# A change to a kernel

A Trainium2 kernel in raw Bass. Each change is traced through the code before it is run; then its result is given, and at the end why.

## The inputs

The reference program's inputs, by name, type and shape:

~~~text
x: float32 [4, 128, 512]
ctx_1024: float32 [4, 2048, 512]
L0_xattn_cos: float32 [2048, 32]
L0_xattn_sin: float32 [2048, 32]
L0_xattn_ln_lat_g: float32 [512]
L0_xattn_ln_lat_b: float32 [512]
L0_xattn_ln_ctx_g: float32 [512]
L0_xattn_ln_ctx_b: float32 [512]
L0_xattn_Wq: float32 [512, 1024]
L0_xattn_Wkv: float32 [512, 2048]
L0_xattn_Wo: float32 [1024, 512]
L0_xattn_bo: float32 [512]
L0_attn_qkv_w: float32 [512, 1536]
L0_attn_qkv_b: float32 [1536]
L0_attn_proj_w: float32 [512, 512]
L0_attn_proj_b: float32 [512]
L0_ffn_router_w: float32 [512, 8]
L0_ffn_sg: float32 [512, 512]
L0_ffn_su: float32 [512, 512]
L0_ffn_sd: float32 [512, 512]
L0_ffn_wg: float32 [8, 512, 512]
L0_ffn_wu: float32 [8, 512, 512]
L0_ffn_wd: float32 [8, 512, 512]
~~~

## The kernel

This version passes the check below. Parts that the changes do not touch are left out, as marked.

~~~python
from contextlib import ExitStack
import concourse.bass as bass
from concourse import mybir
from concourse.alu_op_type import AluOpType as ALU
# ... lines 5 to 10 stand in the diff
BATCH = 4
QUERIES = 128
CTX = 2048
DIM = 512
KT = DIM // P
EPS = 1e-5
HEADS = 16
DHEAD = 64
# ... lines 19 to 31 left out
LHEADS = 16
LD = DIM // LHEADS
# ... lines 34 to 40 stand in the diff
def wait(eng, sem, value):
    if isinstance(value, int) and value <= 0:
        return
    eng.wait_ge(sem, value)
def context_rows(nc, ctx, d, keep):
    def sb(name, shape, dt=F32):
        return ctx.enter_context(nc.sbuf_tensor(name, shape, dt))
    def sem(name):
        return ctx.enter_context(nc.semaphore(name))
# ... lines 50 to 95 left out
        tr = nc.tensor.transpose(r["ps_tr"][:, k, :], r["row_in"][:, slot, k * P:(k + 1) * P], r["ident"][:])
# ... lines 97 to 110 left out
    cols = slice(slot * P, (slot + 1) * P)
# ... lines 112 to 119 left out
        def sb(name, shape, dt=F32):
            return ctx.enter_context(nc.sbuf_tensor(name, shape, dt))
        def sem(name):
            return ctx.enter_context(nc.semaphore(name))
# ... lines 124 to 133 left out
        ones = sb("ones", [P, ROW_TILES, HEADS, 1])
# ... lines 135 to 140 left out
        raw_landed = [sem(f"a_raw_landed{i}") for i in range(2)]
        raw_hi = sem("a_raw_hi")
        raw_lo = sem("a_raw_lo")
        const_ready = sem("a_const_ready")
# ... lines 145 to 163 left out
        block = ctx.enter_context(nc.Block())
# ... lines 165 to 240 left out
            def link(ins):
                chain[0] += 1
                ins.then_inc(dve_step, 1)
                dve.wait_ge(dve_step, chain[0])
# ... lines 245 to 292 left out
        def _(pe):
            pe.wait_ge(const_ready, 4)
            for b in range(BATCH):
                pe.wait_ge(norm_ready, BATCH + b + 1)
                for t in range(KT):
                    tr = nc.tensor.transpose(ps[:, b, t * P:(t + 1) * P], x_in[:, b, t * P:(t + 1) * P], keep["ident"][:])
                tr.then_inc(tr_ready, 1)
            pe.wait_ge(lat_ready, BATCH)
            pe.wait_ge(wq_landed, 16)
            for m in range(PAIRS):
                if m >= 7:
                    pe.wait_ge(q_lo, m - 6)
                for t in range(KT):
                    mm = nc.tensor.matmul(ps[:, q_bank(m), :], wq[:, t, m * P:(m + 1) * P], lat_t[:, t, :],
                                          start=(t == 0), stop=(t == KT - 1))
                mm.then_inc(q_ready, 1)
                if m < ROW_TILES:
                    transpose_row_tile(nc, rows, pe, m, m)
def attend(nc, d, keep, rows):
    with ExitStack() as ctx:
        def sb(name, shape, dt=F32):
            return ctx.enter_context(nc.sbuf_tensor(name, shape, dt))
        def psum(name, shape):
            return ctx.enter_context(nc.psum_tensor(name, shape, F32))
        def sem(name):
            return ctx.enter_context(nc.semaphore(name))
# ... lines 319 to 370 left out
        def run(eng, step):
            for t in range(STEPS):
                step(0, t)
            with eng.Fori(0, BATCH - 1) as b:
                for t in range(STEPS, STEPS + BSTEPS):
                    step(b, t)
            for t in range(STEPS, BSTEPS + VALUE_LAG + 2):
                step(BATCH - 1, t)
# ... lines 379 to 398 left out
        block = ctx.enter_context(nc.Block())
# ... lines 400 to 424 left out
                                     rows["source"][b * ROWS_OF_BATCH + tile]).then_inc(rows["row_landed"][slot], 16)
# ... lines 426 to 625 left out
        def _(pe):
# ... lines 627 to 679 left out
            def weigh(b, pair):
                if exists(b, pair):
# ... lines 682 to 687 left out
                    for j in range(2):
                        wait(pe, p_lo_ready, b * (2 * BSTEPS) + (2 * pair + j + 1))
                        for i in range(ROW_TILES):
# ... lines 691 to 695 left out
                            mm = nc.tensor.matmul(sums[:, j, :], v_hi[:, i, 2 * m + j, :], p_parts[:, 1, j, cols],
# ... lines 697 to 711 left out
def mix(nc, d, keep):
    with ExitStack() as ctx:
        def sb(name, shape, dt=F32):
            return ctx.enter_context(nc.sbuf_tensor(name, shape, dt))
        def sem(name):
            return ctx.enter_context(nc.semaphore(name))
        x3, xt_hi, xt_lo = (keep[n] for n in ("x3", "xt_hi", "xt_lo"))
        ident, wo, routed = keep["ident"], keep["wo"], keep["routed"]
# ... lines 720 to 723 left out
        x_res = sb("x_res", [P, BATCH, DIM])
        qkv_hi = [keep["gate_hi"]] + [sb(f"qkv_hi{j}", [P, KT, DIM], F32R)[:] for j in (1, 2)]
        qkv_lo = [keep["gate_lo"]] + [sb(f"qkv_lo{j}", [P, KT, DIM], F32R)[:] for j in (1, 2)]
# ... lines 727 to 733 stand in the diff
        var_eps = sb("c_var_eps", [P, BATCH])
        rstd = sb("c_rstd", [P, BATCH])
# ... lines 736 to 750 left out
        qkv_landed = [sem(f"c_qkv_landed{j}") for j in range(3)]
        qkv_hi_ready = sem("c_qkv_hi_ready")
        qkv_lo_ready = sem("c_qkv_lo_ready")
        proj_landed = sem("c_proj_landed")
        const_ready = sem("c_const_ready")
        attn_turned = sem("c_attn_turned")
        attn_t_ready = [sem(f"c_attn_t_ready{i}") for i in range(2)]
        wo_done = sem("c_wo_done")
# ... lines 759 to 783 left out
        def tiles(name):
            return d[name].rearrange("(t p) n -> p t n", p=P)
        products = [(0, 0), (0, 1), (0, 2), (1, 0), (1, 1), (1, 2), (2, 0), (2, 1), (3, 0), (3, 1), (2, 2), (3, 2)]
        until_keys = {i: n + 1 for n, (i, j) in enumerate(products) if j == 1}
        block = ctx.enter_context(nc.Block())
        @block.sync
        def _(sp):
            sp.dma_start(late[:], d["attn_scratch"][2]).then_inc(late_landed, 16)
            sp.dma_start(x_res[:], d["x"].rearrange("b n d -> n b d")).then_inc(x_landed, 16)
            sp.dma_start(bo, rows_of("bo", DIM)).then_inc(small_landed, 16)
            sp.dma_start(qkv_b[:], rows_of("qkv_b", 3 * DIM)).then_inc(small_landed, 16)
# ... lines 795 to 805 stand in the diff
            nc.gpsimd.memset(half[:], 0.5).then_inc(const_ready, 1)
            for e in range(EXPERTS):
                number = nc.gpsimd.memset(keep["numbers"][:, e:e + 1], float(e))
            number.then_inc(const_ready, 1)
            pool.wait_ge(const_ready, 3)
# ... lines 811 to 816 stand in the diff
                                        ALU.pow).then_inc(rstd_ready, 1)
            for i, b in enumerate(batch_of):
                powers(i, b)
            for i, b in enumerate(batch_of):
                pool.wait_ge(sums_ready, i + 1)
                nc.gpsimd.tensor_tensor(norms[:, b, :], sums[:, b, :], half[:, b, :], ALU.pow).then_inc(roots_ready, 1)
            for b in range(BATCH):
                powers(BATCH + b, b)
        @block.scalar
        def _(act):
# ... lines 827 to 840 stand in the diff
            for i, b in enumerate(batch_of):
                act.wait_ge(qkv_ready, until_keys[i])
                nc.scalar.activation(squares[b], qkv[:, b, 0:2 * DIM], ACT.Square).then_inc(squares_ready, 1)
# ... lines 844 to 851 left out
            for b in range(BATCH):
                act.wait_ge(x_turned, BATCH + b + 1)
                cols = slice(b * P, (b + 1) * P)
# ... lines 855 to 857 left out
        def _(dve):
            chain = [0]
            def link(ins):
                chain[0] += 1
                ins.then_inc(dve_step, 1)
                dve.wait_ge(dve_step, chain[0])
            def variance(source, b):
                link(nc.vector.bn_stats(stats[:, b, :], source[:, b, :]))
                link(nc.vector.bn_aggr(mean_var[:, b, :], stats[:, b, :]))
                nc.vector.tensor_scalar(var_eps[:, b:b + 1], mean_var[:, b, 1:2], EPS, None, ALU.add).then_inc(var_ready, 1)
            def normalise(source, n, b):
                dve.wait_ge(rstd_ready, n + 1)
# ... lines 870 to 878 stand in the diff
                                      ps[:, 2 * i, :].rearrange("p (t n) -> p t n", n=P)).then_inc(attn_t_ready[0], 1)
            dve.wait_ge(x_landed, 16)
            dve.wait_ge(small_landed, 16 * 4)
            for b in range(BATCH):
                add = nc.vector.tensor_tensor(x_res[:, b, :], x_res[:, b, :], bo, ALU.add)
            link(add)
            def rows_low(i):
                b = batch_of[i]
                cols = slice(b * P, (b + 1) * P)
                dve.wait_ge(hi_ready, i + 1)
                nc.vector.tensor_tensor(xt_lo[:, :, cols], ps[:, 4 + b, :].rearrange("p (t n) -> p t n", n=P),
                                        xt_hi[:, :, cols].bitcast(F32), ALU.subtract).then_inc(lo_ready, 1)
            for i, b in enumerate(batch_of):
                dve.wait_ge(wo_done, i + 1)
                link(nc.vector.tensor_tensor(x_res[:, b, :], ps[:, b, :], x_res[:, b, :], ALU.add))
# ... lines 894 to 900 stand in the diff
                rows_low(i)
            def unit(i):
# ... lines 903 to 908 left out
                nc.vector.tensor_tensor(heads, heads, scale, ALU.mult).then_inc(unit_ready, 1)
            for n, (i, j) in enumerate(products):
                b = batch_of[i]
                dve.wait_ge(qkv_done, n + 1)
                nc.vector.tensor_tensor(qkv[:, b, j * DIM:(j + 1) * DIM], ps[:, n % 8, :],
                                        qkv_b[:, j * DIM:(j + 1) * DIM], ALU.add).then_inc(qkv_ready, 1)
                if j == 1:
                    dve.wait_ge(squares_ready, i + 1)
                    nc.vector.tensor_reduce(sums[:, b, :], squares[b].rearrange("p (h e) -> p h e", e=LD), AX_X,
                                            ALU.add).then_inc(sums_ready, 1)
# ... lines 919 to 927 left out
            for b in range(BATCH):
                add = nc.vector.tensor_tensor(x_res[:, b, :], x_res[:, b, :], proj_b, ALU.add)
# ... lines 930 to 948 left out
        def _(pe):
            def turn(out_bank, source, done):
                for t in range(KT):
                    tr = nc.tensor.transpose(ps[:, out_bank, t * P:(t + 1) * P], source[:, t * P:(t + 1) * P], ident[:])
                tr.then_inc(done, 1)
# ... lines 954 to 985 left out
            for i, b in enumerate(batch_of):
                pe.wait_ge(unit_ready, i + 1)
                turn(4 + b, qkv[:, b, 0:DIM], q_turned)
                for g in range(KT):
                    k = qkv[:, b, DIM + g * P:DIM + (g + 1) * P]
                    v = qkv[:, b, 2 * DIM + g * P:2 * DIM + (g + 1) * P]
                    mm = nc.tensor.matmul(ps[:, b, g * P:(g + 1) * P], k, v, start=True, stop=True)
                mm.then_inc(kv_done, 1)
            for i, b in enumerate(batch_of):
                pe.wait_ge(kv_ready, i + 1)
                pe.wait_ge(q_t_ready, i + 1)
                for g in range(KT):
                    mm = nc.tensor.matmul(ps[:, b, g * P:(g + 1) * P], kv[:, g, b * P:(b + 1) * P],
# ... lines 999 to 1001 left out
            for b in range(BATCH):
                pe.wait_ge(out_t_ready, b + 2 if b < BATCH - 1 else BATCH)
                for t in range(KT):
                    mm = nc.tensor.matmul(ps[:, 4 + b, :], out_t[:, t, b * P:(b + 1) * P], proj_w[:, t, :],
                                          start=(t == 0), stop=(t == KT - 1))
                mm.then_inc(proj_done, 1)
# ... lines 1008 to 1010 left out
            for b in range(BATCH):
                pe.wait_ge(x_t_ready, b + 1)
                for t in range(KT):
                    mm = nc.tensor.matmul(ps[:, 4, b * EXPERTS:(b + 1) * EXPERTS], x_t[:, t, b * P:(b + 1) * P],
                                          router_w[:, t, :], start=(t == 0), stop=(t == KT - 1))
            mm.then_inc(logits_done, 1)
def experts(nc, d, keep):
    with ExitStack() as ctx:
        def sb(name, shape, dt=F32):
# ... lines 1020 to 1097 stand in the diff
            def link(ins):
# ... lines 1099 to 1195 stand in the diff
            return ctx.enter_context(nc.sbuf_tensor(name, shape, dt))
        def sem(name):
            return ctx.enter_context(nc.semaphore(name))
        keep = {"ident": sb("ident", [P, P]), "minus_half": sb("minus_half", [P, 8])}
# ... lines 1200 to 1224 left out
        keep["x3"] = sb("x3", [P, BATCH, DIM])
        keep["xt_hi"] = sb("xt_hi", [P, KT, TOKENS], F32R)
# ... lines 1227 to 1237 stand in the diff
    import numpy as np
    import concourse.bacc as bacc
    from concourse.bass_utils import run_bass_kernel_spmd
# ... lines 1241 to 1246 stand in the diff
        "x": a["x"],
        "ctx": a["ctx_1024"],
# ... lines 1249 to 1257 left out
        "wo": a["L0_xattn_Wo"],
        "bo": a["L0_xattn_bo"],
        "qkv_w": a["L0_attn_qkv_w"],
        "qkv_b": a["L0_attn_qkv_b"],
# ... lines 1262 to 1270 stand in the diff
    for name, value in arrays.items():
        value = np.ascontiguousarray(value)
        feed[f"in_{name}"] = value
        d[name] = nc.dram_tensor(f"in_{name}", value.shape, mybir.dt.from_np(value.dtype), kind="ExternalInput").ap()
# ... lines 1275 to 1278 left out
~~~

## The check

Each version is built for the chip and then run in the instruction-level simulator with its race detector on. The run must end, and the outputs must be finite and agree with the reference within bounds. A version can fail by a data race, a semaphore race, a deadlock, NaN or inf, wrong values, a read of memory that it has not written, or a refusal by the build. The simulator fills memory that was never written with NaN and refuses most reads of bytes that still belong to an earlier tile. The race detector takes semaphore waits and drains, with what follows from them, as order. Queue order serves between TensorE's matmuls and transposes, except in the row-tile case below; on another engine it does not order a compute instruction's write after an earlier compute instruction's read, whatever the distance. It also counts as data races, when nothing orders them, two engines on one PSUM bank and 32-partition quadrant, reads included; two matmuls from different row tiles of one tiling mode into one bank and quadrant; and two Pool instructions in which different Q7 cores both read or both write the same 16 partitions, the cores being counted from each operand's start partition. A wait on an engine's compute instruction covers its earlier compute instructions. Most reads of SBUF or PSUM bytes last written under another tensor's name are refused, padding included.

## Change 1, to the kernel above

~~~diff
--- before.py
+++ after.py
@@ -5,6 +5,7 @@
 F32 = mybir.dt.float32
 F32R = mybir.dt.float32r
 U32 = mybir.dt.uint32
+I32 = mybir.dt.int32
 ACT = mybir.ActivationFunctionType
 AX_X = mybir.AxisListType.X
 P = 128
@@ -34,7 +35,8 @@
 NORM_EPS = 1e-12
 GROUP = P // LD
 EXPERTS = 8
-ALL_EXPERTS = EXPERTS + 1
+EXTRAS = 7
+BLOCKS = EXPERTS + EXTRAS
 GATE, UP, DOWN = range(3)
 WEIGHTS = ("gate", "up", "down")
 TOKENS = BATCH * QUERIES
@@ -727,7 +729,8 @@
         qkv_b = sb("qkv_b", [P, 3 * DIM])
         proj_w = sb("proj_w", [P, KT, DIM])
         router_w = sb("router_w", [P, KT, EXPERTS])
-        x_norm = sb("x_norm", [P, BATCH, DIM])
+        x_norm = keep["x_norm"]
+        zeros = sb("zeros", [P, DIM])
         qkv = sb("qkv", [P, BATCH, 3 * DIM])
         stats = sb("c_stats", [P, BATCH, 6])
         mean_var = sb("c_mean_var", [P, BATCH, 2])
@@ -795,11 +798,17 @@
             sp.dma_start(proj_b, rows_of("proj_b", DIM)).then_inc(small_landed, 16)
             sp.dma_start(router_w[:], tiles("router_w")).then_inc(small_landed, 16)
             for j in range(3):
-                sp.dma_start(keep["raw"][j][:], tiles("qkv_w")[:, :, j * DIM:(j + 1) * DIM]).then_inc(qkv_landed[j], 16)
+                sp.dma_start(keep["split_raw"][j], tiles("qkv_w")[:, :, j * DIM:(j + 1) * DIM]).then_inc(qkv_landed[j], 16)
             sp.dma_start(proj_w[:], tiles("proj_w")).then_inc(proj_landed, 16)
             for w in (GATE, UP, DOWN):
                 sp.wait_ge(qkv_lo_ready, w + 1)
-                sp.dma_start(keep["raw"][w][:], d[WEIGHTS[w]][0].rearrange("(t p) n -> p t n", p=P)).then_inc(keep["raw_landed"][w], 16)
+                sp.dma_start(keep["split_raw"][w], d[WEIGHTS[w]][0]).then_inc(keep["split_landed"][w], 16)
+            sp.wait_ge(wo_done, BATCH)
+            sp.dma_start(keep["split_raw"][3], d["gate"][1]).then_inc(keep["split_landed"][3], 16)
+            sp.dma_start(keep["down_room"], d["down"][1]).then_inc(keep["down_landed"][0], 16)
+            sp.wait_ge(const_ready, 3 + GROUP + 1)
+            sp.dma_start(d["row_scratch"].rearrange("(j p) n -> p j n", p=P),
+                         zeros[:].unsqueeze(1).to_broadcast([P, BLOCKS, DIM])).then_inc(keep["rows_zeroed"], 16)
         @block.gpsimd
         def _(pool):
             nc.gpsimd.memset(block_mask[:], 0.0).then_inc(const_ready, 1)
@@ -811,6 +820,17 @@
             for g in range(GROUP):
                 nc.gpsimd.memset(block_mask[g * LD:(g + 1) * LD, g * LD:(g + 1) * LD], 1.0).then_inc(const_ready, 1)
                 pool.wait_ge(const_ready, 3 + g + 1)
+            nc.gpsimd.memset(zeros[:], 0.0).then_inc(const_ready, 1)
+            for e in range(EXPERTS):
+                nc.gpsimd.memset(keep["starts"][:, e:e + 1], float(e * P))
+                nc.gpsimd.memset(keep["extra_at"][:, e:e + 1], float((EXPERTS - 1 - e) * P))
+            for s in range(EXTRAS):
+                nc.gpsimd.memset(keep["slots"][:, s:s + 1], float(s))
+            nc.gpsimd.memset(keep["all_ones"][:], 1.0)
+            nc.gpsimd.memset(keep["below"][:], 1.0).then_inc(const_ready, 1)
+            pool.wait_ge(const_ready, 3 + GROUP + 2)
+            nc.gpsimd.affine_select(out=keep["below"][:], in_=keep["below"][:], compare_op=ALU.is_gt, fill=0.0,
+                                    base=0, pattern=[[1, P]], channel_multiplier=-1).then_inc(const_ready, 1)
             def powers(n, b):
                 pool.wait_ge(var_ready, n + 1)
                 nc.gpsimd.tensor_tensor(rstd[:, b:b + 1], var_eps[:, b:b + 1], keep["minus_half"][:, 0:1],
@@ -827,14 +847,14 @@
             def turned(out, bank, done):
                 nc.scalar.activation(out, ps[:, bank, :].rearrange("p (t n) -> p t n", n=P), ACT.Copy).then_inc(done, 1)
             def split_high(w):
-                act.wait_ge(keep["raw_landed"][w], 16)
-                nc.scalar.activation(keep["gate_hi"], keep["raw"][w][:], ACT.Copy).then_inc(keep["raw_hi"][w], 1)
+                act.wait_ge(keep["split_landed"][w], 16)
+                nc.scalar.activation(keep["gate_hi"], keep["split_raw"][w], ACT.Copy).then_inc(keep["split_hi"], 1)
             for i, b in enumerate(batch_of):
                 act.wait_ge(attn_turned, 2 * i + 2)
                 turned(attn_t[:, KT:2 * KT, b * P:(b + 1) * P], 2 * i + 1, attn_t_ready[1])
             for j in range(3):
                 act.wait_ge(qkv_landed[j], 16)
-                nc.scalar.activation(qkv_hi[j], keep["raw"][j][:], ACT.Copy).then_inc(qkv_hi_ready, 1)
+                nc.scalar.activation(qkv_hi[j], keep["split_raw"][j], ACT.Copy).then_inc(qkv_hi_ready, 1)
             for i, b in enumerate(batch_of):
                 act.wait_ge(x_turned, i + 1)
                 turned(xt_hi[:, :, b * P:(b + 1) * P], 4 + b, hi_ready)
@@ -870,9 +890,9 @@
                 nc.vector.tensor_scalar(x_norm[:, b, :], source[:, b, :], mean_var[:, b, 0:1],
                                         rstd[:, b:b + 1], ALU.subtract, ALU.mult).then_inc(norm_ready, 1)
             def split_low(w):
-                dve.wait_ge(keep["raw_hi"][w], 1)
-                nc.vector.tensor_tensor(keep["gate_lo"], keep["raw"][w][:], keep["gate_hi"].bitcast(F32),
-                                        ALU.subtract).then_inc(keep["raw_lo"][w], 1)
+                dve.wait_ge(keep["split_hi"], 1)
+                nc.vector.tensor_tensor(keep["gate_lo"], keep["split_raw"][w], keep["gate_hi"].bitcast(F32),
+                                        ALU.subtract).then_inc(keep["split_lo"], 1)
             for i, b in enumerate(batch_of):
                 dve.wait_ge(attn_turned, 2 * i + 1)
                 nc.vector.tensor_copy(attn_t[:, 0:KT, b * P:(b + 1) * P],
@@ -894,7 +914,7 @@
                 variance(x_res, b)
                 if i < 3:
                     dve.wait_ge(qkv_hi_ready, i + 1)
-                    nc.vector.tensor_tensor(qkv_lo[i], keep["raw"][i][:], qkv_hi[i].bitcast(F32),
+                    nc.vector.tensor_tensor(qkv_lo[i], keep["split_raw"][i], qkv_hi[i].bitcast(F32),
                                             ALU.subtract).then_inc(qkv_lo_ready, 1)
                 normalise(x_res, i, b)
             for i in range(BATCH):
@@ -1020,78 +1040,187 @@
             return ctx.enter_context(nc.sbuf_tensor(name, shape, dt))
         def sem(name):
             return ctx.enter_context(nc.semaphore(name))
-        x3, xt_hi, xt_lo, routed = (keep[n] for n in ("x3", "xt_hi", "xt_lo", "routed"))
-        raw = keep["raw"]
-        w_hi = [keep["gate_hi"]] + [sb(f"{n}_hi", [P, KT, DIM], F32R)[:] for n in ("up", "down")]
-        w_lo = [keep["gate_lo"]] + [sb(f"{n}_lo", [P, KT, DIM], F32R)[:] for n in ("up", "down")]
+        x3, xt_hi, xt_lo, routed, x_norm = (keep[n] for n in ("x3", "xt_hi", "xt_lo", "routed", "x_norm"))
+        numbers, slots, starts, extra_at, below, ones = (keep[n] for n in ("numbers", "slots", "starts", "extra_at", "below", "all_ones"))
+        raw, down = keep["split_raw"], [keep["down_room"]] + [sb(f"down{i}", [P, KT, DIM])[:] for i in range(2)]
+        w_hi = [keep["gate_hi"]] + [sb(f"w_hi{i}", [P, KT, DIM], F32R)[:] for i in range(1, 4)]
+        w_lo = [keep["gate_lo"]] + [sb(f"w_lo{i}", [P, KT, DIM], F32R)[:] for i in range(1, 4)]
         silu = sb("silu", [P, 2, TOKENS])
         hidden = sb("hidden", [P, 2, TOKENS])
         h_hi = sb("h_hi", [P, KT, TOKENS], F32R)
         h_lo = sb("h_lo", [P, KT, TOKENS], F32R)
         y = sb("y", [P, BATCH, DIM])
+        rows = sb("e_rows", [P, 3, DIM])
+        rt_hi = sb("rt_hi", [P, 2, KT, P], F32R)
+        rt_lo = sb("rt_lo", [P, 2, KT, P], F32R)
+        ht = sb("ht", [P, 2, KT, P])
+        y_out = sb("y_out", [P, 2, DIM])
         total = sb("total", [P, BATCH])
         top = sb("top", [P, BATCH, 8])
         top_at = sb("top_at", [P, BATCH, 8], U32)
         top_atf = sb("top_atf", [P, BATCH, 8])
-        share = sb("share", [P, 2, BATCH, EXPERTS])
-        weight = sb("weight", [P, BATCH])
+        chosen = sb("chosen", [P, 2, BATCH, EXPERTS])
+        before = sb("before", [P, BATCH + 1, EXPERTS])
+        both = sb("both", [P, BATCH, EXPERTS])
+        extra = sb("extra", [P, 4, EXPERTS + 4])
+        count = sb("count", [P, 2, EXPERTS])
+        place = sb("place", [P, BATCH, EXPERTS])
+        spread = sb("spread", [P, 2, BATCH, EXPERTS])
+        pos_f = sb("pos_f", [P, 2, BATCH])
+        pos = sb("pos", [P, 2, BATCH], I32)
+        past = sb("past", [P, EXTRAS, EXPERTS])
+        owner_f = sb("owner_f", [P, EXTRAS])
+        owner = sb("owner", [P, EXTRAS], I32)
         ps_gate = ctx.enter_context(nc.psum_tensor("ps_gate", [P, 2, 512], F32))
         ps_up = ctx.enter_context(nc.psum_tensor("ps_up", [P, 2, 512], F32))
         ps_y = ctx.enter_context(nc.psum_tensor("ps_y", [P, BATCH, 512], F32))
-        raw_landed, raw_hi, raw_lo = keep["raw_landed"], keep["raw_hi"], keep["raw_lo"]
+        ps_rows = ps_gate[:, 1, :].rearrange("p (t n) -> p t n", n=P)
+        ps_turn = ps_up[:, 1, :].rearrange("p (t n) -> p t n", n=P)
+        ranks = ps_y[:, 0, 0:BATCH * EXPERTS].rearrange("p (b e) -> p b e", e=EXPERTS)
+        counts = ps_y[:, 0, BATCH * EXPERTS:(BATCH + 1) * EXPERTS]
+        gathered = [h_hi[:].bitcast(F32), h_lo[:].bitcast(F32)]
+        raw_landed, split_hi, split_lo = keep["split_landed"], keep["split_hi"], keep["split_lo"]
+        down_landed = keep["down_landed"]
         gate_up_done = sem("gate_up_done")
         silu_ready = sem("silu_ready")
         hidden_ready = sem("hidden_ready")
         h_hi_ready = sem("h_hi_ready")
         h_lo_ready = sem("h_lo_ready")
-        down_done = sem("down_done")
+        shared_done = sem("shared_done")
         exp_ready = sem("exp_ready")
         router_step = sem("router_step")
-        weight_ready = sem("weight_ready")
+        before_ready = sem("before_ready")
+        ranks_done = sem("ranks_done")
+        pos_ready = sem("pos_ready")
+        owner_ready = sem("owner_ready")
+        scattered = sem("scattered")
+        rows_landed = [sem(f"rows_landed{i}") for i in range(3)]
+        rows_turned = sem("rows_turned")
+        rt_hi_ready = sem("rt_hi_ready")
+        rt_lo_ready = sem("rt_lo_ready")
+        gate_done = sem("gate_done")
+        up_done = sem("up_done")
+        e_silu_ready = sem("e_silu_ready")
+        e_hidden_ready = sem("e_hidden_ready")
+        h_turned = sem("h_turned")
+        ht_ready = sem("ht_ready")
+        e_down_done = sem("e_down_done")
+        y_copied = sem("y_copied")
+        e_stored = [sem(f"e_stored{i}") for i in range(2)]
+        fetched = [sem(f"fetched{b}") for b in range(BATCH)]
         y_added = sem("y_added")
+        out_ready = sem("out_ready")
+        first_added = sem("first_added")
         y_stored = sem("y_stored")
-        def run(eng, expert):
-            expert(0, first=True, last=False)
-            with eng.Fori(1, ALL_EXPERTS - 1) as e:
-                expert(e, first=False, last=False)
-            expert(ALL_EXPERTS - 1, first=False, last=True)
+        def unit_of(j, w):
+            return 3 + 2 * j + w
         block = ctx.enter_context(nc.Block())
         @block.sync
         def _(sp):
-            def expert(e, first, last):
-                if not first:
-                    for w in (GATE, UP, DOWN):
-                        wait(sp, raw_lo[w], e)
-                        sp.dma_start(raw[w][:], d[WEIGHTS[w]][e].rearrange("(t p) n -> p t n", p=P)).then_inc(raw_landed[w], 16)
-            run(sp, expert)
-            for b in range(BATCH):
-                sp.wait_ge(y_added, BATCH * (ALL_EXPERTS - 1) + b + 1)
+            def load_unit(v, expert):
+                sp.wait_ge(split_lo, v - 3)
+                sp.dma_start(raw[v % 4], d[WEIGHTS[(v - 3) % 2]][expert]).then_inc(raw_landed[v % 4], 16)
+            def load_down(j, expert):
+                if j >= 3:
+                    sp.wait_ge(e_down_done, j - 2)
+                sp.dma_start(down[j % 3], d["down"][expert]).then_inc(down_landed[j % 3], 16)
+            def load_rows(j):
+                if j >= 3:
+                    sp.wait_ge(rows_turned, j - 2)
+                sp.dma_start(rows[:, j % 3, :], d["row_scratch"][j * P:(j + 1) * P, :]).then_inc(rows_landed[j % 3], 16)
+            expert_of = {j: j + 1 for j in range(EXPERTS)}
+            def find_expert(j):
+                if j >= EXPERTS:
+                    s = j - EXPERTS
+                    expert_of[j] = sp.value_load(owner[0:1, s:s + 1], min_val=1, max_val=EXPERTS)
+            load_unit(unit_of(0, UP), 1)
+            load_unit(unit_of(1, GATE), 2)
+            load_down(1, 2)
+            load_unit(unit_of(1, UP), 2)
+            load_unit(unit_of(2, GATE), 3)
+            sp.wait_ge(scattered, 16 * 2 * BATCH)
+            load_rows(0)
+            load_rows(1)
+            sp.wait_ge(owner_ready, 1)
+            for j in range(2, BLOCKS):
+                if j > 2:
+                    find_expert(j)
+                    load_unit(unit_of(j, GATE), expert_of[j])
+                load_unit(unit_of(j, UP), expert_of[j])
+                load_rows(j)
+                load_down(j, expert_of[j])
+            for b in range(BATCH):
+                sp.wait_ge(out_ready, b + 1)
                 sp.dma_start(d["out"][b], y[:, b, :]).then_inc(y_stored, 16)
             sp.wait_ge(y_stored, 16 * BATCH)
+        @block.gpsimd
+        def _(pool):
+            pool.wait_ge(keep["rows_zeroed"], 16)
+            pool.wait_ge(pos_ready, 1)
+            for b in range(BATCH):
+                for k in range(2):
+                    nc.gpsimd.indirect_dma_start(d["row_scratch"], bass.IndirectOffsetOnAxis(pos[:, k, b:b + 1], 0),
+                                                 x_norm[:, b, :], None).then_inc(scattered, 16)
+            for i in range(2):
+                pool.wait_ge(e_stored[i], 16 * ((BLOCKS + 1 - i) // 2))
+            for b in range(BATCH):
+                for k in range(2):
+                    nc.gpsimd.indirect_dma_start(gathered[k][:, b, :], None, d["y_scratch"],
+                                                 bass.IndirectOffsetOnAxis(pos[:, k, b:b + 1], 0)).then_inc(fetched[b], 16)
         @block.scalar
         def _(act):
-            def split_high(w, e):
-                wait(act, raw_landed[w], 16 * (e + 1))
-                if w == DOWN:
-                    wait(act, down_done, BATCH * e)
-                else:
-                    wait(act, gate_up_done, KT * e)
-                nc.scalar.activation(w_hi[w], raw[w][:], ACT.Copy).then_inc(raw_hi[w], 1)
-            split_high(UP, 0)
+            def split_high(v):
+                act.wait_ge(raw_landed[v % 4], 16 * (v // 4 + 1))
+                if v == 4:
+                    act.wait_ge(gate_up_done, KT)
+                elif v == 5:
+                    act.wait_ge(gate_up_done, KT)
+                elif v == 6:
+                    act.wait_ge(shared_done, BATCH)
+                elif v >= 7:
+                    act.wait_ge(up_done if (v - 7) % 2 else gate_done, (v - 7) // 2 + 1)
+                nc.scalar.activation(w_hi[v % 4], raw[v % 4], ACT.Copy).then_inc(split_hi, 1)
+            def rows_high(j):
+                act.wait_ge(rows_turned, j + 1)
+                if j >= 2:
+                    act.wait_ge(up_done, j - 1)
+                nc.scalar.activation(rt_hi[:, j % 2], ps_rows, ACT.Copy).then_inc(rt_hi_ready, 1)
             nc.scalar.activation(routed[:], routed[:], ACT.Exp).then_inc(exp_ready, 1)
-            def expert(e, first, last):
-                split_high(DOWN, e)
-                for f in range(KT):
-                    n = e * KT + f
-                    wait(act, gate_up_done, n + 1)
-                    wait(act, hidden_ready, n - 1)
-                    nc.scalar.activation(silu[:, f % 2, :], ps_gate[:, f % 2, :], ACT.Silu).then_inc(silu_ready, 1)
-                    wait(act, hidden_ready, n + 1)
-                    nc.scalar.activation(h_hi[:, f, :], hidden[:, f % 2, :], ACT.Copy).then_inc(h_hi_ready, 1)
-                if not last:
-                    split_high(GATE, e + 1)
-                    split_high(UP, e + 1)
-            run(act, expert)
+            split_high(1)
+            split_high(2)
+            split_high(3)
+            for f in range(KT):
+                act.wait_ge(gate_up_done, f + 1)
+                if f >= 2:
+                    act.wait_ge(hidden_ready, f - 1)
+                nc.scalar.activation(silu[:, f % 2, :], ps_gate[:, f % 2, :], ACT.Silu).then_inc(silu_ready, 1)
+                act.wait_ge(hidden_ready, f + 1)
+                nc.scalar.activation(h_hi[:, f, :], hidden[:, f % 2, :], ACT.Copy).then_inc(h_hi_ready, 1)
+            split_high(4)
+            rows_high(0)
+            for j in range(BLOCKS + 1):
+                if j + 1 < BLOCKS:
+                    split_high(unit_of(j + 1, GATE))
+                if j >= 1:
+                    act.wait_ge(h_turned, j)
+                    if j >= 3:
+                        act.wait_ge(e_down_done, j - 2)
+                    nc.scalar.activation(ht[:, (j - 1) % 2], ps_turn, ACT.Copy).then_inc(ht_ready, 1)
+                if j < BLOCKS:
+                    act.wait_ge(gate_done, j + 1)
+                    if j >= 2:
+                        act.wait_ge(e_hidden_ready, j - 1)
+                    nc.scalar.activation(silu[:, j % 2, :], ps_gate[:, 0, :], ACT.Silu).then_inc(e_silu_ready, 1)
+                if j + 1 < BLOCKS:
+                    rows_high(j + 1)
+                    split_high(unit_of(j + 1, UP))
+                if j >= 1:
+                    act.wait_ge(e_down_done, j)
+                    if j >= 3:
+                        act.wait_ge(e_stored[(j - 1) % 2], 16 * ((j - 1) // 2))
+                    nc.scalar.activation(y_out[:, (j - 1) % 2, :], ps_y[:, (j - 1) % 2, :], ACT.Copy).then_inc(y_copied, 1)
+                    act.wait_ge(y_copied, j)
+                    nc.scalar.dma_start(d["y_scratch"][(j - 1) * P:j * P, :], y_out[:, (j - 1) % 2, :]).then_inc(e_stored[(j - 1) % 2], 16)
         @block.vector
         def _(dve):
             chain = [0]
@@ -1099,97 +1228,202 @@
                 chain[0] += 1
                 ins.then_inc(router_step, 1)
                 dve.wait_ge(router_step, chain[0])
-            def split_low(w, e):
-                wait(dve, raw_hi[w], e + 1)
-                nc.vector.tensor_tensor(w_lo[w], raw[w][:], w_hi[w].bitcast(F32), ALU.subtract).then_inc(raw_lo[w], 1)
-            def router_probabilities():
+            def per_token(a):
+                return a.unsqueeze(2).to_broadcast([P, BATCH, EXPERTS])
+            def split_low(v):
+                dve.wait_ge(split_hi, v + 1)
+                nc.vector.tensor_tensor(w_lo[v % 4], raw[v % 4], w_hi[v % 4].bitcast(F32), ALU.subtract).then_inc(split_lo, 1)
+            def rows_low(j):
+                dve.wait_ge(rt_hi_ready, j + 1)
+                nc.vector.tensor_tensor(rt_lo[:, j % 2], ps_rows, rt_hi[:, j % 2].bitcast(F32), ALU.subtract).then_inc(rt_lo_ready, 1)
+            def choose():
                 dve.wait_ge(exp_ready, 1)
                 link(nc.vector.tensor_reduce(total[:], routed[:], AX_X, ALU.add))
                 link(nc.vector.reciprocal(total[:], total[:]))
-                for b in range(BATCH):
-                    prob = nc.vector.tensor_scalar(routed[:, b, :], routed[:, b, :], total[:, b:b + 1], None, ALU.mult)
-                link(prob)
-            def router_best():
+                link(nc.vector.tensor_tensor(routed[:], routed[:], per_token(total[:]), ALU.mult))
                 for b in range(BATCH):
                     best = nc.vector.max(top[:, b, :], routed[:, b, :])
                 link(best)
                 for b in range(BATCH):
                     where = nc.vector.max_index(top_at[:, b, :], top[:, b, :], routed[:, b, :])
                 link(where)
-                nc.vector.tensor_copy(top_atf[:], top_at[:])
+                link(nc.vector.tensor_copy(top_atf[:], top_at[:]))
+                every = numbers[:].unsqueeze(1).to_broadcast([P, BATCH, EXPERTS])
+                for k in range(2):
+                    one = nc.vector.tensor_tensor(chosen[:, k], every, per_token(top_atf[:, :, k]), ALU.is_equal)
+                link(one)
+                nc.vector.memset(before[:, 0, :], 0.0)
+                link(nc.vector.tensor_tensor(both[:], chosen[:, 0], chosen[:, 1], ALU.add))
+                nc.vector.tensor_copy(before[:, 1, :], both[:, 0, :])
+                link(nc.vector.memset(extra[:], 0.0))
+                for b in range(1, BATCH):
+                    so_far = nc.vector.tensor_tensor(before[:, b + 1, :], before[:, b, :], both[:, b, :], ALU.add)
+                    if b < BATCH - 1:
+                        link(so_far)
+                so_far.then_inc(before_ready, 1)
+            def shares():
                 link(nc.vector.tensor_tensor(total[:], top[:, :, 0], top[:, :, 1], ALU.add))
                 link(nc.vector.tensor_scalar(total[:], total[:], 1e-9, None, ALU.add))
                 link(nc.vector.reciprocal(total[:], total[:]))
-            def router_shares():
-                for b in range(BATCH):
-                    scaled = nc.vector.tensor_scalar(top[:, b, 0:2], top[:, b, 0:2], total[:, b:b + 1], None, ALU.mult)
-                link(scaled)
+                link(nc.vector.tensor_tensor(top[:, :, 0:2], top[:, :, 0:2],
+                                             total[:].unsqueeze(2).to_broadcast([P, BATCH, 2]), ALU.mult))
+            def find_places():
+                dve.wait_ge(ranks_done, 1)
+                def seen(i):
+                    return extra[:, i, 4:4 + EXPERTS]
+                link(nc.vector.tensor_scalar(count[:, 0, :], counts, P + 0.5, None, ALU.is_gt))
+                link(nc.vector.scalar_tensor_tensor(count[:, 1, :], counts, 2 * P + 0.5, count[:, 0, :], ALU.is_gt, ALU.add))
+                link(nc.vector.scalar_tensor_tensor(seen(0), counts, 3 * P + 0.5, count[:, 1, :], ALU.is_gt, ALU.add))
+                for i, by in enumerate((1, 2, 4)):
+                    link(nc.vector.tensor_tensor(seen(i + 1), seen(i), extra[:, i, 4 - by:4 - by + EXPERTS], ALU.add))
+                link(nc.vector.tensor_tensor(count[:, 0, :], seen(3), seen(0), ALU.subtract))
+                link(nc.vector.scalar_tensor_tensor(count[:, 1, :], count[:, 0, :], float(P), extra_at[:], ALU.mult, ALU.add))
+                link(nc.vector.scalar_tensor_tensor(place[:], ranks, P - 0.5, count[:, 1, :].unsqueeze(1).to_broadcast([P, BATCH, EXPERTS]),
+                                                    ALU.is_gt, ALU.mult))
+                link(nc.vector.tensor_tensor(place[:], ranks, place[:], ALU.add))
+                link(nc.vector.tensor_tensor(place[:], place[:], starts[:].unsqueeze(1).to_broadcast([P, BATCH, EXPERTS]), ALU.add))
                 for k in range(2):
-                    for b in range(BATCH):
-                        part = nc.vector.tensor_scalar(share[:, k, b, :], keep["numbers"][:], top_atf[:, b, k:k + 1],
-                                                       top[:, b, k:k + 1], ALU.is_equal, ALU.mult)
+                    part = nc.vector.tensor_tensor(spread[:, k], chosen[:, k], place[:], ALU.mult)
                 link(part)
-                link(nc.vector.tensor_tensor(share[:, 0], share[:, 0], share[:, 1], ALU.add))
-            split_low(UP, 0)
-            router = (router_probabilities, router_best, router_shares)
-            def expert(e, first, last):
-                split_low(DOWN, e)
-                for f in range(KT):
-                    n = e * KT + f
-                    wait(dve, silu_ready, n + 1)
-                    wait(dve, h_lo_ready, n - 1)
-                    nc.vector.tensor_tensor(hidden[:, f % 2, :], ps_up[:, f % 2, :], silu[:, f % 2, :], ALU.mult).then_inc(hidden_ready, 1)
-                    wait(dve, h_hi_ready, n + 1)
-                    nc.vector.tensor_tensor(h_lo[:, f, :], hidden[:, f % 2, :], h_hi[:, f, :].bitcast(F32), ALU.subtract).then_inc(h_lo_ready, 1)
-                    if first and f < len(router):
-                        router[f]()
-                if not last:
-                    split_low(GATE, e + 1)
-                    split_low(UP, e + 1)
-                if not first:
-                    wait(dve, y_added, BATCH * e)
-                    nc.vector.tensor_copy(weight[:], share[:, 0, :, e - 1]).then_inc(weight_ready, 1)
-                    wait(dve, weight_ready, e)
-                for b in range(BATCH):
-                    wait(dve, down_done, BATCH * e + (b + 1))
-                    if first:
-                        add = nc.vector.tensor_tensor(y[:, b, :], ps_y[:, b, :], x3[:, b, :], ALU.add)
-                    else:
-                        add = nc.vector.scalar_tensor_tensor(y[:, b, :], ps_y[:, b, :], weight[:, b:b + 1], y[:, b, :],
-                                                             ALU.mult, ALU.add)
-                    add.then_inc(y_added, 1)
-            run(dve, expert)
+                link(nc.vector.tensor_reduce(pos_f[:], spread[:], AX_X, ALU.add))
+                nc.vector.tensor_copy(pos[:], pos_f[:]).then_inc(pos_ready, 1)
+            def find_owners():
+                link(nc.vector.tensor_tensor(past[:], extra[:, 3, 4:4 + EXPERTS].unsqueeze(1).to_broadcast([P, EXTRAS, EXPERTS]),
+                                             slots[:].unsqueeze(2).to_broadcast([P, EXTRAS, EXPERTS]), ALU.is_le))
+                link(nc.vector.tensor_reduce(owner_f[:], past[:], AX_X, ALU.add))
+                link(nc.vector.tensor_scalar(owner_f[:], owner_f[:], EXPERTS - 1.0, 1.0, ALU.min, ALU.add))
+                nc.vector.tensor_copy(owner[:], owner_f[:]).then_inc(owner_ready, 1)
+            split_low(1)
+            choose()
+            split_low(2)
+            for f in range(KT):
+                dve.wait_ge(silu_ready, f + 1)
+                if f >= 2:
+                    dve.wait_ge(h_lo_ready, f - 1)
+                nc.vector.tensor_tensor(hidden[:, f % 2, :], ps_up[:, f % 2, :], silu[:, f % 2, :], ALU.mult).then_inc(hidden_ready, 1)
+                dve.wait_ge(h_hi_ready, f + 1)
+                nc.vector.tensor_tensor(h_lo[:, f, :], hidden[:, f % 2, :], h_hi[:, f, :].bitcast(F32), ALU.subtract).then_inc(h_lo_ready, 1)
+                if f == 0:
+                    find_places()
+                    find_owners()
+                if f == 1:
+                    shares()
+                    split_low(3)
+            split_low(4)
+            for b in range(BATCH):
+                dve.wait_ge(shared_done, b + 1)
+                nc.vector.tensor_tensor(y[:, b, :], ps_y[:, b, :], x3[:, b, :], ALU.add).then_inc(y_added, 1)
+            rows_low(0)
+            for j in range(BLOCKS):
+                if j + 1 < BLOCKS:
+                    split_low(unit_of(j + 1, GATE))
+                dve.wait_ge(e_silu_ready, j + 1)
+                dve.wait_ge(up_done, j + 1)
+                if j >= 2:
+                    dve.wait_ge(h_turned, j - 1)
+                nc.vector.tensor_tensor(hidden[:, j % 2, :], ps_up[:, 0, :], silu[:, j % 2, :], ALU.mult).then_inc(e_hidden_ready, 1)
+                if j + 1 < BLOCKS:
+                    rows_low(j + 1)
+                    split_low(unit_of(j + 1, UP))
+            for b in range(BATCH):
+                dve.wait_ge(fetched[b], 32)
+                dve.wait_ge(y_added, b + 1)
+                nc.vector.scalar_tensor_tensor(y[:, b, :], gathered[0][:, b, :], top[:, b, 0:1], y[:, b, :],
+                                               ALU.mult, ALU.add).then_inc(first_added, 1)
+                dve.wait_ge(first_added, b + 1)
+                nc.vector.scalar_tensor_tensor(y[:, b, :], gathered[1][:, b, :], top[:, b, 1:2], y[:, b, :],
+                                               ALU.mult, ALU.add).then_inc(out_ready, 1)
         @block.tensor
         def _(pe):
             def product(out, left, right, first, last):
                 nc.tensor.matmul(out, left[0], right[0], start=first, stop=False)
                 nc.tensor.matmul(out, left[0], right[1], start=False, stop=False)
                 return nc.tensor.matmul(out, left[1], right[0], start=False, stop=last)
-            def expert(e, first, last):
-                for f in range(KT):
-                    wait(pe, hidden_ready, e * KT + (f - 1))
-                    for out, w in ((ps_gate, GATE), (ps_up, UP)):
-                        if f == 0:
-                            wait(pe, raw_lo[w], e + 1)
-                        for t in range(KT):
-                            cols = slice(f * P, (f + 1) * P)
-                            mm = product(out[:, f % 2, :], (w_hi[w][:, t, cols], w_lo[w][:, t, cols]),
-                                         (xt_hi[:, t, :], xt_lo[:, t, :]), t == 0, t == KT - 1)
-                    mm.then_inc(gate_up_done, 1)
-                wait(pe, raw_lo[DOWN], e + 1)
+            def turn(to, source, t):
+                return nc.tensor.transpose(to[:, t, :], source[:, t * P:(t + 1) * P], keep["ident"][:])
+            def rank_tokens():
+                pe.wait_ge(before_ready, 1)
+                nc.tensor.matmul(ps_y[:, 0, 0:(BATCH + 1) * EXPERTS], ones[:], before[:].rearrange("p b e -> p (b e)"),
+                                 start=True, stop=False)
+                nc.tensor.matmul(ps_y[:, 0, 0:BATCH * EXPERTS], below[:], both[:].rearrange("p b e -> p (b e)"),
+                                 start=False, stop=True).then_inc(ranks_done, 1)
+            for f in range(KT):
+                if f >= 2:
+                    pe.wait_ge(hidden_ready, f - 1)
+                for out, w in ((ps_gate, GATE), (ps_up, UP)):
+                    if f == 0:
+                        pe.wait_ge(split_lo, w + 1)
+                    for t in range(KT):
+                        cols = slice(f * P, (f + 1) * P)
+                        mm = product(out[:, f % 2, :], (w_hi[w][:, t, cols], w_lo[w][:, t, cols]),
+                                     (xt_hi[:, t, :], xt_lo[:, t, :]), t == 0, t == KT - 1)
+                mm.then_inc(gate_up_done, 1)
+                if f == 0:
+                    rank_tokens()
+            pe.wait_ge(split_lo, DOWN + 1)
+            pe.wait_ge(pos_ready, 1)
+            for t in range(KT):
+                pe.wait_ge(h_lo_ready, t + 1)
+                for b in range(BATCH):
+                    cols = slice(b * P, (b + 1) * P)
+                    mm = product(ps_y[:, b, :], (h_hi[:, t, cols], h_lo[:, t, cols]),
+                                 (w_hi[DOWN][:, t, :], w_lo[DOWN][:, t, :]), t == 0, t == KT - 1)
+                    if t == KT - 1:
+                        mm.then_inc(shared_done, 1)
+            pe.wait_ge(rows_landed[0], 16)
+            for t in range(KT):
+                tr = turn(ps_rows, rows[:, 0, :], t)
+            tr.then_inc(rows_turned, 1)
+            for j in range(BLOCKS + 1):
+                if j < BLOCKS:
+                    pe.wait_ge(rt_lo_ready, j + 1)
+                    if j >= 1:
+                        pe.wait_ge(e_silu_ready, j)
+                    v = unit_of(j, GATE)
+                    pe.wait_ge(split_lo, v + 1)
+                if j >= 1:
+                    pe.wait_ge(e_hidden_ready, j)
+                    if j >= 2:
+                        pe.wait_ge(ht_ready, j - 1)
                 for t in range(KT):
-                    wait(pe, h_lo_ready, e * KT + (t + 1))
-                    if t == 0:
-                        wait(pe, y_added, BATCH * e)
-                    for b in range(BATCH):
-                        cols = slice(b * P, (b + 1) * P)
-                        mm = product(ps_y[:, b, :], (h_hi[:, t, cols], h_lo[:, t, cols]),
-                                     (w_hi[DOWN][:, t, :], w_lo[DOWN][:, t, :]), t == 0, t == KT - 1)
-                        if t == KT - 1:
-                            mm.then_inc(down_done, 1)
-            run(pe, expert)
+                    if j < BLOCKS:
+                        mm = product(ps_gate[:, 0, :], (rt_hi[:, j % 2, t, :], rt_lo[:, j % 2, t, :]),
+                                     (w_hi[v % 4][:, t, :], w_lo[v % 4][:, t, :]), t == 0, t == KT - 1)
+                    if j >= 1:
+                        tr = turn(ps_turn, hidden[:, (j - 1) % 2, :], t)
+                if j < BLOCKS:
+                    mm.then_inc(gate_done, 1)
+                if j >= 1:
+                    tr.then_inc(h_turned, 1)
+                if j < BLOCKS:
+                    v = unit_of(j, UP)
+                    pe.wait_ge(split_lo, v + 1)
+                    if j + 1 < BLOCKS:
+                        pe.wait_ge(rows_landed[(j + 1) % 3], 16 * ((j + 1) // 3 + 1))
+                    for t in range(KT):
+                        mm = product(ps_up[:, 0, :], (rt_hi[:, j % 2, t, :], rt_lo[:, j % 2, t, :]),
+                                     (w_hi[v % 4][:, t, :], w_lo[v % 4][:, t, :]), t == 0, t == KT - 1)
+                        if j + 1 < BLOCKS:
+                            tr = turn(ps_rows, rows[:, (j + 1) % 3, :], t)
+                    mm.then_inc(up_done, 1)
+                    if j + 1 < BLOCKS:
+                        tr.then_inc(rows_turned, 1)
+                if j >= 1:
+                    m = j - 1
+                    pe.wait_ge(ht_ready, m + 1)
+                    pe.wait_ge(down_landed[m % 3], 16 * (m // 3 + 1))
+                    if m >= 2:
+                        pe.wait_ge(y_copied, m - 1)
+                    else:
+                        pe.wait_ge(y_added, BATCH)
+                    for t in range(KT):
+                        mm = nc.tensor.matmul(ps_y[:, m % 2, :], ht[:, m % 2, t, :], down[m % 3][:, t, :],
+                                              start=(t == 0), stop=(t == KT - 1))
+                    mm.then_inc(e_down_done, 1)
 def program(nc, d):
     d["q_scratch"] = nc.dram_tensor("q_scratch", (PAIRS, P, BATCH, 2 * QUERIES), F32).ap()
+    d["row_scratch"] = nc.dram_tensor("row_scratch", (BLOCKS * P, DIM), F32).ap()
+    d["y_scratch"] = nc.dram_tensor("y_scratch", (BLOCKS * P, DIM), F32).ap()
     d["attn_scratch"] = nc.dram_tensor("attn_scratch", (BATCH, P, INNER), F32).ap()
     with ExitStack() as ctx:
         def sb(name, shape, dt=F32):
@@ -1227,11 +1461,18 @@
         keep["xt_lo"] = sb("xt_lo", [P, KT, TOKENS], F32R)
         keep["routed"] = sb("routed", [P, BATCH, EXPERTS])
         keep["numbers"] = sb("numbers", [P, EXPERTS])
-        keep["raw"] = [sb(f"{n}_raw", [P, KT, DIM]) for n in WEIGHTS]
+        for n in ("starts", "extra_at"):
+            keep[n] = sb(n, [P, EXPERTS])
+        keep["slots"] = sb("slots", [P, EXTRAS])
+        keep["below"], keep["all_ones"] = (sb(n, [P, P]) for n in ("below", "all_ones"))
+        keep["x_norm"] = sb("x_norm", [P, BATCH, DIM])
+        keep["split_raw"] = [sb(f"{n}_raw", [P, KT, DIM])[:] for n in WEIGHTS] + [keep["wo"][:, 0:KT, :]]
+        keep["down_room"] = keep["wo"][:, KT:2 * KT, :]
         keep["gate_hi"], keep["gate_lo"] = keep["x_hi"][:, 0], keep["x_hi"][:, 1]
-        keep["raw_landed"] = [sem(f"{n}_landed") for n in WEIGHTS]
-        keep["raw_hi"] = [sem(f"{n}_hi_ready") for n in WEIGHTS]
-        keep["raw_lo"] = [sem(f"{n}_lo_ready") for n in WEIGHTS]
+        keep["split_landed"] = [sem(f"split_landed{i}") for i in range(4)]
+        keep["split_hi"], keep["split_lo"] = sem("split_hi"), sem("split_lo")
+        keep["down_landed"] = [sem(f"down_landed{i}") for i in range(3)]
+        keep["rows_zeroed"] = sem("rows_zeroed")
         mix(nc, d, keep)
         experts(nc, d, keep)
 def kernel(**inputs):
@@ -1241,6 +1482,8 @@
     a = {name: np.asarray(value) for name, value in inputs.items()}
     def column(v):
         return v.reshape(KT, P).T
+    def tiled(w):
+        return np.ascontiguousarray(w.reshape(-1, KT, P, DIM).transpose(0, 2, 1, 3))
     wkv = a["L0_xattn_Wkv"]
     wk = wkv[:, :INNER].reshape(DIM, HEADS // 4, 4, 2, HALF).transpose(0, 1, 3, 4, 2).reshape(DIM, INNER)
     arrays = {
@@ -1262,9 +1505,9 @@
         "proj_w": a["L0_attn_proj_w"],
         "proj_b": a["L0_attn_proj_b"],
         "router_w": a["L0_ffn_router_w"],
-        "gate": np.concatenate([a["L0_ffn_sg"][None], a["L0_ffn_wg"]]),
-        "up": np.concatenate([a["L0_ffn_su"][None], a["L0_ffn_wu"]]),
-        "down": np.concatenate([a["L0_ffn_sd"][None], a["L0_ffn_wd"]]),
+        "gate": tiled(np.concatenate([a["L0_ffn_sg"][None], a["L0_ffn_wg"]])),
+        "up": tiled(np.concatenate([a["L0_ffn_su"][None], a["L0_ffn_wu"]])),
+        "down": tiled(np.concatenate([a["L0_ffn_sd"][None], a["L0_ffn_wd"]])),
     }
     nc = bacc.Bacc("TRN2", target_bir_lowering=False, num_devices=1, dynamic_dma_scratch_size=2048)
     feed, d = {}, {}
~~~

### Trace

1. Hunks in order.
- Constants: I32, EXTRAS=7, BLOCKS=15.
- mix buffers: x_norm moves to keep; `zeros` [P,512] is allocated in mix.
- mix SP: `split_raw`, `split_landed`; loads of gate[1] and down[1] into the wo room; a DMA of `zeros` to row_scratch incrementing `rows_zeroed`.
- mix Pool: memsets of zeros, starts, extra_at, slots, all_ones, below; then affine_select.
- mix ACT/DVE: split semaphores become the shared `split_hi`, `split_lo`.
- experts: routing, indirect scatter and gather, 15 blocks, ps_gate/ps_up/ps_y reused.
- program and host: scratch DRAM, keep entries, tiled weights.

2. Routing arithmetic. `below` keeps 1 where i - p > 0, so `below.T @ both` counts earlier partitions; `ones.T @ before` adds earlier batches. Column 4 of `before` is the total. Thresholds 128.5, 256.5, 384.5 give 0..3 extras, enough since a token picks two distinct experts (count at most 512). Extras sum below 1024/128 = 8, so at most 7. For rank 128 and expert e: e*128 + 128 + excl*128 + (7-e)*128 = (8+excl)*128. Highest block is 14. Prefix shifts read columns 3:11, 2:10, 0:8 of a 12-wide row zeroed by a linked memset. Owner = count of inclusive sums <= s, capped at 7, plus 1, which lies within 1..8. These values hold.

3. Pool constants. const_ready: 3 + 4 group memsets = 7, zeros makes 8, below 9. SP waits 3+GROUP+1 = 8, so zeros is written before its DMA. Pool waits 9 before affine_select rewrites `below`. The uncounted memsets precede the `below` memset on the same engine, and a wait on it covers them. All start at partition 0, after the wait for the last group memset, so no Q7 core crossing arises.

4. wo room. SP waits `wo_done` BATCH before both loads, so the projection reads are over. The name stays wo_room.

5. Weight units. v=0,1,2 shared; 3+2j+w after. load_unit(4) waits split_lo 1, load_unit(7) waits 4, load_unit(8) waits 5. ACT v=4 needs raw_landed[0] >= 32 and gate_up_done 4; v=6 shared_done 4; v=7 gate_done 1; v=8 up_done 1; v=31 gate_done 13. Each frees w_hi[v%4] after its last matmul. One load is in flight per semaphore.

6. Deadlock at the start? ACT splits 1,2,3; DVE does split_low(1), choose, split_low(2). PE f=0 then rank_tokens needs before_ready, already given by choose. DVE find_places gets ranks_done, then pos_ready. At f=1 split_low(3) brings split_lo to 4, and SP issues unit 7, waits scattered 128, loads rows 0 and 1. PE turns rows 0 after the shared down. ACT rows_high(0), DVE rows_low(0), PE j=0 follow.

7. Middle trip j=5. PE needs rt_lo_ready 6, e_silu_ready 5, split_lo 14, e_hidden_ready 5, ht_ready 4: all from trip 4 or before. PE's up phase gives rows_turned 7, which ACT's rows_high(6) wants. load_down(5) wants e_down_done 3, from PE trip 3, whose units and rows_landed for block 4 were issued earlier. Last trip j=15: e_hidden_ready 15, h_turned 15, ht_ready 15, down 14. No cycle.

8. PSUM. ps_gate[:,0] is rewritten after e_silu_ready j; ps_up[:,0] after e_hidden_ready j; ps_rows after rt_lo_ready; ps_turn after ht_ready; ps_y bank m%2 after y_copied m-1 or y_added 4. The ranks in ps_y bank 0 are protected by `pe.wait_ge(pos_ready, 1)`. DVE and ACT reads of ps_rows are separated by rt_hi_ready. Banks come to 2+2+4 = 8.

9. SBUF reuse on one engine. DVE rewrites hidden[:,0] at j=0 after reading it at f=2: e_silu_ready 1 follows gate_done, which follows PE's h_lo_ready 4. Closed. hidden j>=2 waits h_turned j-1; ht waits e_down_done j-2; y_out waits e_stored. For m=2 that is 16*1, store 0 landed.

10. DRAM. Scatter waits rows_zeroed; row loads wait 16*8 = 128; gathers wait e_stored[0] = 128 and e_stored[1] = 112, meaning 8 and 7 stores. Gathers write h_hi and h_lo after all matmul reads. fetched[b] = 32 is the full sum of two.

11. Lifetime of `zeros`. It is allocated under mix's ExitStack. Its reader is `zeros[:].unsqueeze(1).to_broadcast(...)` with `.then_inc(keep["rows_zeroed"], 16)`, SP's last instruction in mix. Who waits on rows_zeroed? Only `pool.wait_ge(keep["rows_zeroed"], 16)` in experts; unchanged lines cannot name this new semaphore. When mix returns, the bytes are freed and experts allocates over them. The other loads SP leaves in flight at that point go into keep buffers, unlike this one.

12. Does experts write those bytes early? Printed mix tensors ahead of zeros: x_res 8192, four qkv halves 32768, qkv_b 6144, proj_w 8192, router_w 128 = 55424 bytes, plus unprinted U. In experts: down1-2 to 16384, w_hi to 40960, w_lo to 65536, silu to 69632, hidden to 73728, h_hi to 81920, h_lo to 90112, y to 98304, further tensors to about 120832. With moderate U, zeros falls under w_lo[3], silu, hidden, h_hi, h_lo or y. ACT and DVE first write w_lo[3], silu, hidden, h_hi and h_lo after split and gate/up waits; none of these first writes follows rows_zeroed. The scatter-dependent chain starts only at `rows_landed[0]`.

13. Could a block-end drain order it? The Trainium skill's DMA page (DMA: Bandwidth & Descriptors) says that the ordering an author has is the DMA's completion semaphore, and that the same queue orders nothing. An engine drain at the boundary shows SP idle, not the DMA's read finished. The printed code itself waits on y_stored at its end. No printed line closes this.

14. SBUF space: experts need about 120 KiB and printed keep entries roughly 90 KiB, with lines left out; the total cannot be formed.

15. Weighing: routing, counts and PSUM hold. The open item is the unawaited read of `zeros` against writes by experts' ACT or DVE over its freed bytes, in practice long finished but ordered by nothing printed. It depends on placement and on what the block boundary supplies. The forecast is a data race, with moderate confidence.

Verdict before the run: it fails with a data race (chance of passing: 42 in 100).

### Result

The version failed with a data race.

~~~text
RaceCondition: Single-core race (core 0)
WRITE(h_hi) without proper synchronization with prior op READ(zeros) that updates rows_zeroed to 16, but this WRITE only waited on rows_zeroed >= 0. The prior op is SDMA packets on HWDGE queue of SP (qSPDynamicHW) engines 0,1,2,3,4,5,6,7,8,9,10,11,12,13,14,15 (#675 on engine 0).
Prior Instruction I-9960 :  SP DMACopy wait:S[c_const_ready]>=8 out=[dt.float32@row_scratch_set:[[512, 128], [65536, 15], [1, 512]]] in=[dt.float32@zeros_set:[[512, 128], [0, 15], [1, 512]]] queue=qSPDynamicHW mode=Copy oob_is_err=True cce_op=AluOpType.bypass single_packet=False ant_dge_precooked=True  update:S[rows_zeroed]+=16
Current Instruction I-10977 : ACT Activation wait:S[hidden_ready]>=2 out=[dt.float32r@h_hi_set+512:[[2048, 128], [1, 512]]] in=[dt.float32@hidden_set+512:[[1024, 128], [1, 512]], 0, 1, 0] func=ActivationFunctionType.Copy  update:S[h_hi_ready]++1
~~~

## Trying a fix

Steps 11 and 12 found this fault: the prior READ(zeros) is SP's row_scratch DMA, I-9960, and the late WRITE(h_hi) is ACT's f=1 copy, I-10977, at rows_zeroed >= 0. A wait before ACT's Exp also precedes every DVE write and load_down(1) through exp_ready, split_hi and split_lo.

~~~diff
--- before.py
+++ after.py
@@ -1186,4 +1186,5 @@
                     act.wait_ge(up_done, j - 1)
                 nc.scalar.activation(rt_hi[:, j % 2], ps_rows, ACT.Copy).then_inc(rt_hi_ready, 1)
+            act.wait_ge(keep["rows_zeroed"], 16)
             nc.scalar.activation(routed[:], routed[:], ACT.Exp).then_inc(exp_ready, 1)
             split_high(1)
~~~

The DMA's full 16 now precedes every ACT write in experts, and DVE's and SP's writes to new tensors follow ACT; Pool already waits. The DMA depends only on wo_done and const_ready 8 in mix, so no cycle arises, and no space is added. The run stopped before scatter, gathers and most blocks, so a second fault there, perhaps among the indirect DMAs or value_load, is the main risk. Chance of passing: 77 in 100.

The patched version passed the check.

The pass confirms that ordering experts' ACT after `rows_zeroed` clears the race and that the scatter, gathers and `value_load` pass too; the patched version was not run on a chip. This cures the fault. It gives up the overlap of the zeroing DMA with ACT's experts work and what follows it. "depends only on wo_done and const_ready 8" is false: SP first passes its `qkv_lo_ready` waits, also in mix. "The run stopped before scatter" is not shown: DVE raises `pos_ready` before the `hidden_ready` 2 that ACT's f=1 copy waited for, so Pool may already have issued scatters.

## Why change 1 failed

The rule comes from the Trainium skill's DMA page: only the full completion increment shows a DMA finished. The phase boundary does not stand in for it here. Before the change no printed line of mix sent a DMA out of a buffer scoped to mix.

On a chip the order is likewise missing. Harm to the output is doubtful: used rows are scattered after `rows_zeroed`, gathers fetch only those, and `h_hi` values caught in padding rows would be finite. Not run.

The trace in hindsight. Steps 11 to 13 decided it. Step 12's recount holds: 55424 printed bytes before `zeros`, and `h_hi` at 73728 to 81920 in experts. It rested on an unprinted amount U and so named several candidates; the message settles it as `h_hi`. The f=1 slice spans 75776 to 77824, so, if both stacks start at one address, U lies between 18304 and 22400. Step 13's doubt, whether the block boundary orders the DMA's read, is settled by the message: it does not in this check. Its "the same queue orders nothing" goes too far: within one queue of one DMA engine, a later packet's write comes after an earlier packet's read. ACT's write is in no DMA queue, so the verdict does not change. Step 14 leaves space open; the patched version allocates nothing more and passed.

To carry over. When a change issues a DMA from a buffer scoped to one phase, check that every write of the reused bytes in the next phase, by an engine or by a DMA that does not follow it within one queue of one DMA engine, is ordered after the first DMA's finish, which its full completion count shows; a wait on one engine covers only what follows from it.
